# A change to a kernel

A Trainium2 kernel in Tile for eight cores. Each change is traced through the code before it is run; then its result is given, and at the end why.

## The inputs

From the reference program:

~~~python
kernel_name = 'mk_adj_resnorm_d2_adj_r2_9dc927'
~~~

The reference program's inputs, by name, type and shape, before any split over the cores:

~~~text
x: bfloat16 [4096, 128]
adj: bfloat16 [4096, 4096]
L0_gnn_gat_W: bfloat16 [3, 128, 128]
L0_gnn_gat_a: bfloat16 [3, 256, 1]
L0_gnn_edge_Wih: bfloat16 [384, 128]
L0_gnn_edge_Whh: bfloat16 [384, 128]
L0_gnn_edge_bih: bfloat16 [384]
L0_gnn_edge_bhh: bfloat16 [384]
L0_gnn_node_Wih: bfloat16 [384, 128]
L0_gnn_node_Whh: bfloat16 [384, 128]
L0_gnn_node_bih: bfloat16 [384]
L0_gnn_node_bhh: bfloat16 [384]
L1_gnn_W: bfloat16 [128, 128]
~~~

## The kernel

This version passes the check below.

~~~python
from contextlib import ExitStack
import concourse.bass as bass
from concourse import mybir
from concourse.masks import make_identity
BF = mybir.dt.bfloat16
F32 = mybir.dt.float32
ALU = mybir.AluOpType
AF = mybir.ActivationFunctionType
AX = mybir.AxisListType
PSUM = bass.MemoryType.PSUM
N, H, NH = 4096, 128, 3
RPC = N // 8
NT = RPC // 128
NJ = N // 128
KW = 32
HK = NH * KW
STEP = 64.0
SIG = 11.0
SHIFT = 34.74771391695638
FLOOR = 2.1e-14
TWO66 = float(2 ** 66)
EPS = 1e-5
def plan_tiles(n_y, n_p):
    ys = [int((k + 0.5) * NJ / n_y) for k in range(n_y)]
    rest = [j for j in range(NJ) if j not in ys]
    gap = (len(rest) - 5) / n_p
    pls = [rest[1 + int(k * gap)] for k in range(n_p)]
    kinds = {j: "Y" if j in ys else ("P" if j in pls else "S") for j in range(NJ)}
    act, dve, pool = 1.2, 2.2, 7.5
    steps, pend = [], []
    yq = list(ys)
    for j in rest:
        steps.append((act, 0, "E", j))
        act += 1.72
        pend.append((act, j))
    mq = list(pend)
    while mq or yq:
        ready = [m for m in mq if kinds[m[1]] == "S"]
        for m in [m for m in mq if kinds[m[1]] == "P"]:
            t = max(pool, m[0])
            steps.append((t, 1, "M", m[1]))
            pool = t + 3.1
            steps.append((pool, 2, "N", m[1]))
            mq.remove(m)
        if ready and (ready[0][0] <= dve or not yq):
            t = max(dve, ready[0][0])
            steps.append((t, 1, "M", ready[0][1]))
            dve = t + 0.9
            steps.append((dve, 2, "N", ready[0][1]))
            mq.remove(ready[0])
        elif yq:
            j = yq.pop(0)
            steps.append((dve, 1, "L", j))
            dve += 1.85
            steps.append((dve, 2, "N", j))
    steps.sort()
    return kinds, [(k, j) for _, _, k, j in steps]
def input_shard_spec():
    return {}
def kernel(tc, ins, outs):
    nc = tc.nc
    out = outs[0]
    adj, x = ins["adj"], ins["x"]
    pid = nc.partition_id()
    groups = [list(range(8))]
    kinds, steps = plan_tiles(13, 8)
    with ExitStack() as ctx:
        cst = ctx.enter_context(tc.tile_pool(name="cst", bufs=1))
        big = ctx.enter_context(tc.tile_pool(name="big", bufs=1))
        ps = ctx.enter_context(tc.tile_pool(name="ps", bufs=1, space=PSUM))
        ctx.enter_context(tc.manual_schedule())
        ph1 = ExitStack()
        natp = ph1.enter_context(tc.tile_pool(name="natp", bufs=1))
        def bank(b, nm, shape=(128, RPC), dt=F32):
            return ps.tile(list(shape), dt, tag=f"b{b}", name=nm)
        xb = [big.tile([128, 4, 128], BF, name=f"xb{r}") for r in range(8)]
        nat = [natp.tile([128, NT, 512], BF, name=f"nat{r}") for r in range(8)]
        def load_x(r, eng):
            blk = (pid + r) % 8
            eng.dma_start(out=xb[r][:], in_=x[bass.ds(blk * 512, 512), :].rearrange("(p t) h -> p t h", t=4))
        def load_adj(r, eng):
            blk = (pid + r) % 8
            return eng.dma_start(out=nat[r][:], in_=adj[bass.ds(pid * RPC, RPC), bass.ds(blk * 512, 512)].rearrange("(p t) c -> p t c", t=NT))
        rows = cst.tile([18, 128], BF, name="rows")
        gw = cst.tile([128, NH, 128], BF, name="gw")
        wn = cst.tile([128, 13, 128], BF, name="wn")
        epst = cst.tile([128, 1], F32, name="epst")
        scr = cst.tile([128, 1], F32, name="scr")
        load_x(0, nc.sync)
        for r in range(4):
            load_adj(r, nc.sync)
        nc.scalar.dma_start(out=rows[0:6, :], in_=ins["L0_gnn_gat_a"][:, :, :].rearrange("h (s f) o -> (h s) (f o)", s=2))
        nc.scalar.dma_start(out=gw[:], in_=ins["L0_gnn_gat_W"][:, :, :].rearrange("h k m -> k h m"))
        nc.vector.memset(epst[:], EPS)
        nc.scalar.activation(scr[:], epst[:], AF.Sign)
        for k, nm in enumerate(["edge_bih", "edge_bhh", "node_bih", "node_bhh"]):
            nc.scalar.dma_start(out=rows[6 + 3 * k:9 + 3 * k, :], in_=ins["L0_gnn_" + nm][:].rearrange("(g f) -> g f", g=3))
        idb = cst.tile([128, 128], BF, name="idb")
        idf = cst.tile([128, 128], F32, name="idf")
        nid = cst.tile([128, 128], BF, name="nid")
        kst = cst.tile([128, KW], F32, name="kst")
        ckp = cst.tile([128, KW], F32, name="ckp")
        onesb = cst.tile([128, 1], BF, name="onesb")
        make_identity(nc, idb[:])
        nc.gpsimd.iota(kst[:], [[1, KW]], base=0, channel_multiplier=0, allow_small_or_imprecise_dtypes=True)
        nc.vector.tensor_copy(idf[:], idb[:])
        nc.vector.tensor_scalar(nid[:], idb[:], -1.0, 1.0, ALU.mult, ALU.add)
        nc.vector.memset(onesb[:], 1.0)
        nc.vector.tensor_scalar(ckp[:], kst[:], STEP, SHIFT, ALU.mult, ALU.add)
        idv = idb[0:HK, 0:HK].rearrange("p (h k) -> p h k", h=NH)
        Dm = cst.tile([HK, NH, KW], BF, name="Dm")
        nc.gpsimd.memset(Dm[:], 0.0)
        nc.gpsimd.tensor_copy(Dm[:, :, 1:KW], idv[:, :, 0:KW - 1])
        nc.gpsimd.tensor_tensor(Dm[:, :, 0:KW - 1], Dm[:, :, 0:KW - 1], idv[:, :, 0:KW - 1], ALU.subtract)
        pk0 = cst.tile([HK, 1], F32, name="pk0")
        k31 = cst.tile([HK, 1], F32, name="k31")
        nc.vector.tensor_reduce(pk0[:], idv[:, :, 0], AX.X, ALU.add)
        nc.vector.tensor_reduce(k31[:], idv[:, :, KW - 1], AX.X, ALU.add)
        nc.vector.tensor_scalar(k31[:], k31[:], -1.0, 1.0, ALU.mult, ALU.add)
        hmk = cst.tile([HK, NH], F32, name="hmk")
        nc.gpsimd.memset(hmk[:], 0.0)
        for h in range(NH):
            nc.gpsimd.memset(hmk[32 * h:32 * h + 32, h:h + 1], 1.0)
        blk = cst.tile([HK, NH, 128], BF, name="blk")
        blc = cst.tile([HK, NH, 128], BF, name="blc")
        nc.gpsimd.tensor_copy(blk[:], hmk[:].unsqueeze(2).to_broadcast([HK, NH, 128]))
        nc.gpsimd.tensor_scalar(blc[:].rearrange("p h f -> p (h f)"), blk[:].rearrange("p h f -> p (h f)"), k31[:], None, ALU.mult)
        colp = bank(0, "colp", (128, 1024), BF)
        nc.tensor.transpose(colp[:, 0:6], rows[0:6, :], idb[0:6, 0:6])
        gwp = bank(2, "gwp", (128, 1024), BF)
        for h in range(NH):
            nc.tensor.transpose(gwp[:, h * 128:(h + 1) * 128], gw[:, h, :], idb[:])
        xtp = bank(1, "xtp", (128, 1024), BF)
        for t in range(4):
            nc.tensor.transpose(xtp[:, t * 128:(t + 1) * 128], xb[0][:, t, :], idb[:])
        acol = cst.tile([128, 6], BF, name="acol")
        nc.vector.tensor_copy(acol[:], colp[:, 0:6])
        gwT = cst.tile([128, NH, 128], BF, name="gwT")
        nc.vector.tensor_copy(gwT[:].rearrange("p a b -> p (a b)"), gwp[:, 0:384])
        xT = cst.tile([128, 512], BF, name="xT")
        nc.scalar.copy(xT[:], xtp[:, 0:512])
        wap = bank(3, "wap", (128, 6))
        for h in range(NH):
            nc.tensor.matmul(wap[:, 2 * h:2 * h + 2], lhsT=gwT[:, h, :], rhs=acol[:, 2 * h:2 * h + 2], start=True, stop=True)
        wab = cst.tile([128, 2, 6], BF, name="wab")
        nc.vector.tensor_copy(wab[:, 0, :], wap[:])
        nc.vector.tensor_tensor(wab[:, 1, :], wap[:], wab[:, 0, :], ALU.subtract)
        up = bank(4, "up", (128, NT, 12))
        for t in range(NT):
            nc.tensor.matmul(up[:, t, :], lhsT=xT[:, t * 128:(t + 1) * 128], rhs=wab[:].rearrange("p a b -> p (a b)"), start=True, stop=True)
        u32 = cst.tile([128, NT, 6], F32, name="u32")
        uo = cst.tile([128, NT, 2, 6], BF, name="uo")
        nc.vector.tensor_copy(u32[:], up[:, :, 0:6])
        nc.vector.tensor_tensor(u32[:], up[:, :, 6:12], u32[:], ALU.add)
        nc.vector.tensor_copy(uo[:, :, 0, :], u32[:])
        u_last = nc.vector.tensor_tensor(uo[:, :, 1, :], u32[:], uo[:, :, 0, :], ALU.subtract)
        ub_all = cst.tile([128, 16, NT * 12], BF, name="ub_all")
        with tc.collective(replica_groups=groups, shared_outs=[ub_all[:]], sems=1) as cc:
            (recv,) = cc.sems
            src = uo[:].rearrange("p t a b -> p (t a b)")
            inc = cc.remote_dma_broadcast_einops(ub_all[:, 0:8, :], src, remote_sem=recv, repeat="R p f -> S p R f")
            inc += cc.remote_dma_broadcast_einops(ub_all[:, 8:16, :], src, remote_sem=recv, repeat="R p f -> S p R f")
            cc.wait_inc(recv, inc, acquire=[ub_all[:]])
        ub = cst.tile([128, NJ, 12], BF, name="ub")
        for r in range(4, 8):
            d = load_adj(r, nc.sync)
            if r == 4:
                tc.add_manual_dep(d.ins, u_last.ins.name, mybir.DependencyInfo(mybir.DependencyClass.Sync, mybir.DependencyReason.DATA), reason="keep the queue short until u is sent")
        for k, nm in enumerate(["edge_Wih", "edge_Whh", "node_Wih", "node_Whh"]):
            nc.sync.dma_start(out=wn[:, 3 * k:3 * k + 3, :], in_=ins["L0_gnn_" + nm][:, :].rearrange("(p g) f -> p g f", g=3))
        nc.sync.dma_start(out=wn[:, 12, :], in_=ins["L1_gnn_W"][:, :])
        for r in range(1, 8):
            load_x(r, nc.sync)
        At = [big.tile([128, 2, RPC], BF, name=f"At{q}") for q in range(NJ // 2)]
        Pt = [big.tile([128, 2, RPC], BF, name=f"Pt{q}") for q in range(NJ // 2)]
        def At_(jt):
            return At[jt // 2][:, jt % 2, :]
        def Pt_(jt):
            return Pt[jt // 2][:, jt % 2, :]
        dnm = cst.tile([128, NT, 128], F32, name="dnm")
        dn = cst.tile([128, NT], F32, name="dn")
        dnp1 = cst.tile([128, NT], F32, name="dnp1")
        pu = bank(5, "pu", (128, NT, 12))
        def gather_u(r):
            for jj in range(4):
                jt = 4 * r + jj
                for t in range(NT):
                    nc.tensor.matmul(pu[:, t, :], lhsT=Pt_(jt)[:, t * 128:(t + 1) * 128], rhs=ub[:, jt, :], start=(jt == 0 and t == 0), stop=(jt == NJ - 1), skip_group_check=True)
        for r in range(8):
            natv = nat[r][:].rearrange("p t (q s) -> p t s q", s=4)
            if r == 0:
                for t in range(NT):
                    sq = natv[:, t, t, :]
                    nc.vector.tensor_tensor(dnm[:, t, :], sq, idb[:], ALU.mult)
                    nc.vector.tensor_tensor(sq, sq, nid[:], ALU.mult)
            for s in range(2):
                q = 2 * r + s
                tp = bank(q % 4, f"atp{q}", (128, 2, 512), BF)
                for b in range(2):
                    for t in range(NT):
                        nc.tensor.transpose(tp[:, b, t * 128:(t + 1) * 128], natv[:, t, 2 * s + b, :], idb[:])
                nc.vector.tensor_copy(At[q][:], tp[:])
                if q % 2 == 0 or q % 4 == 1:
                    nc.scalar.activation(Pt[q][:], tp[:], AF.Sign)
                else:
                    nc.vector.tensor_scalar(Pt[q][:], At[q][:], 0.0, None, ALU.is_gt)
            if r == 1:
                nc.vector.tensor_reduce(dn[:], dnm[:], AX.X, ALU.add)
                nc.vector.tensor_scalar(dnp1[:], dn[:], 1.0, None, ALU.add)
            if r == 4:
                nc.vector.tensor_copy(ub[:].rearrange("p j c -> p (j c)"), ub_all[:].rearrange("p a b -> p (a b)")[:, bass.ds(pid * (NT * 12), NJ * 12)])
            if r >= 4:
                gather_u(2 * (r - 4))
                if r < 7:
                    gather_u(2 * (r - 4) + 1)
        gather_u(7)
        e_own = cst.tile([128, NT, 6], F32, name="e_own")
        etmp = cst.tile([128, NT, 6], F32, name="etmp")
        nc.vector.tensor_copy(etmp[:], pu[:, :, 0:6])
        nc.vector.tensor_tensor(etmp[:], etmp[:], pu[:, :, 6:12], ALU.add)
        nc.vector.scalar_tensor_tensor(e_own[:], etmp[:], 0.2, etmp[:], ALU.mult, ALU.max)
        e_all = cst.tile([128, 16, NT * 6], F32, name="e_all")
        with tc.collective(replica_groups=groups, shared_outs=[e_all[:]], sems=1) as cc:
            (recv,) = cc.sems
            src = e_own[:].rearrange("p t s -> p (t s)")
            inc = cc.remote_dma_broadcast_einops(e_all[:, 0:8, :], src, remote_sem=recv, repeat="R p f -> S p R f")
            inc += cc.remote_dma_broadcast_einops(e_all[:, 8:16, :], src, remote_sem=recv, repeat="R p f -> S p R f")
            cc.wait_inc(recv, inc, acquire=[e_all[:]])
        mp = bank(2, "mp", (128, 1024), BF)
        nc.tensor.transpose(mp[:, 512:530], rows[:], idb[0:18, 0:18])
        dnh = cst.tile([128, NT], BF, name="dnh")
        nc.vector.tensor_copy(dnh[:], dn[:])
        for t in range(NT):
            nc.tensor.transpose(mp[:, t * 128:(t + 1) * 128], dnh[:, t:t + 1].to_broadcast([128, 128]), idb[:])
        bia = cst.tile([128, 12], F32, name="bia")
        nc.vector.tensor_copy(bia[:], mp[:, 518:530])
        dnb = cst.tile([128, RPC], BF, name="dnb")
        nc.vector.tensor_copy(dnb[:], mp[:, 0:512])
        brz = cst.tile([128, 2, 2], F32, name="brz")
        for g in range(2):
            nc.vector.tensor_tensor(brz[:, g, :], bia[:, 6 * g:6 * g + 2], bia[:, 6 * g + 3:6 * g + 5], ALU.add)
        wT = cst.tile([128, 13, 128], BF, name="wT")
        for k in range(4):
            tp = bank((0, 1, 3, 7)[k], f"wtp{k}", (128, 1024), BF)
            for g in range(3):
                nc.tensor.transpose(tp[:, g * 128:(g + 1) * 128], wn[:, 3 * k + g, :], idb[:])
            if k == 0:
                nc.tensor.transpose(tp[:, 384:512], wn[:, 12, :], idb[:])
            nc.scalar.copy(wT[:, 3 * k:3 * k + 3, :].rearrange("f a b -> f (a b)").rearrange("f (p g) -> f g p", g=3), tp[:, 0:384].rearrange("f (g p) -> f g p", g=3))
            if k == 0:
                nc.scalar.copy(wT[:, 12, :], tp[:, 384:512])
        hnp = bank(0, "hnp")
        nc.tensor.matmul(hnp[:], lhsT=wT[:, 11, :], rhs=xT[:], start=True, stop=True)
        hep = bank(1, "hep")
        nc.tensor.matmul(hep[:], lhsT=wT[:, 5, :], rhs=xT[:], start=True, stop=True)
        hn = cst.tile([128, RPC], BF, name="hn")
        he = cst.tile([128, RPC], BF, name="he")
        nc.scalar.activation(hn[:], hnp[:], AF.Identity, bias=bia[:, 11:12])
        nc.scalar.activation(he[:], hep[:], AF.Identity, bias=bia[:, 5:6])
        wgi = cst.tile([128, NH, 3, 128], BF, name="wgi")
        for h in range(NH):
            wp = bank((2, 3, 7)[h], f"wgp{h}", (128, 384))
            nc.tensor.matmul(wp[:], lhsT=gwT[:, h, :], rhs=wT[:, 6:9, :].rearrange("p a b -> p (a b)"), start=True, stop=True)
            nc.scalar.copy(wgi[:, h].rearrange("p a b -> p (a b)"), wp[:])
        nsp = bank(4, "nsp")
        for jt in range(NJ):
            nc.tensor.matmul(nsp[:], lhsT=xb[jt // 4][:, jt % 4, :], rhs=At_(jt), start=(jt == 0), stop=(jt == NJ - 1))
        nsT = cst.tile([128, RPC], BF, name="nsT")
        nc.scalar.copy(nsT[:], nsp[:])
        dg = cst.tile([128, NT, 128], BF, name="dg")
        efl = e_all[:].rearrange("p a b -> p (a b)")
        em1 = cst.tile([128, NH], F32, name="em1")
        emx = cst.tile([128, NH], F32, name="emx")
        nc.vector.tensor_reduce(em1[:], efl[:, 0:192].rearrange("p (j h s) -> p s h j", s=2, h=NH)[:, 0], AX.X, ALU.max)
        emp = bank(7, "emp", (128, NH, 128))
        for h in range(NH):
            nc.tensor.transpose(emp[:, h, :], em1[:, h:h + 1].to_broadcast([128, 128]), idf[:])
        ej = cst.tile([128, NJ, 6], F32, name="ej")
        nc.vector.tensor_copy(ej[:].rearrange("p a b -> p (a b)"), efl[:, bass.ds(pid * (NT * 6), 8 * NT * 6)])
        nc.vector.tensor_reduce(emx[:], emp[:], AX.X, ALU.max)
        epj = ej[:].rearrange("p j (h s) -> p s j h", s=2)[:, 0]
        xe = cst.tile([128, NJ, NH], F32, name="xe")
        nc.vector.tensor_tensor(xe[:], epj, emx[:].unsqueeze(1).to_broadcast([128, NJ, NH]), ALU.subtract)
        sw = bank(6, "sw", (HK, RPC))
        wpool = ph1.enter_context(tc.tile_pool(name="wpool", bufs=3))
        wTy = {}
        for c in range(8):
            arg = wpool.tile([128, 4 * NH, KW], F32, tag="arg", name=f"arg{c}")
            ww = wpool.tile([128, 4, HK], BF, tag="ww", name=f"ww{c}")
            xec = xe[:, 4 * c:4 * c + 4, :].rearrange("p j h -> p (j h)")
            nc.vector.tensor_tensor(arg[:], xec.unsqueeze(2).to_broadcast([128, 4 * NH, KW]), ckp[:].unsqueeze(1).to_broadcast([128, 4 * NH, KW]), ALU.add)
            nc.vector.tensor_scalar(arg[:], arg[:], SHIFT, None, ALU.min)
            nc.scalar.activation(ww[:].rearrange("p j k -> p (j k)"), arg[:].rearrange("p j k -> p (j k)"), AF.Exp)
            yj = [b for b in range(4) if kinds[4 * c + b] == "Y"]
            if yj:
                wtp = bank((7, 5)[c % 2], f"wyp{c}", (128, 1024), BF)
                wT4 = big.tile([HK, len(yj), 128], BF, name=f"wT4_{c}")
            for b in range(4):
                jt = 4 * c + b
                nc.tensor.matmul(sw[:], lhsT=ww[:, b, :], rhs=Pt_(jt), start=(jt == 0), stop=(jt == NJ - 1))
                if b in yj:
                    k = yj.index(b)
                    nc.tensor.transpose(wtp[0:HK, k * 128:(k + 1) * 128], ww[:, b, :], idb[:])
                    wTy[jt] = wT4[:, k, :]
            if yj:
                nc.scalar.activation(wT4[:].rearrange("p a b -> p (a b)"), wtp[0:HK, 0:len(yj) * 128], AF.Copy, scale=1.0 / TWO66)
        eb = cst.tile([128, NJ, NH], F32, name="eb")
        nc.vector.tensor_scalar(eb[:], xe[:], SIG, None, ALU.subtract)
        pr, pz, pi = bank(3, "epr"), bank(5, "epz"), bank(4, "epi")
        for k, pp in ((0, pr), (1, pz)):
            nc.tensor.matmul(pp[:], lhsT=wT[:, 3 + k, :], rhs=xT[:], start=True, stop=False)
            nc.tensor.matmul(pp[:], lhsT=wT[:, k, :], rhs=nsT[:], start=False, stop=True)
        ind = cst.tile([HK, RPC], BF, name="ind")
        nc.vector.tensor_scalar(ind[:], sw[:], FLOOR, None, ALU.is_le)
        lsb = [bank(h, f"lsb{h}") for h in range(NH)]
        for h in range(NH):
            nc.tensor.matmul(lsb[h][:], lhsT=blc[:, h, :], rhs=ind[:], start=True, stop=True)
        ohp = bank(7, "ohp", (HK, RPC))
        nc.tensor.matmul(ohp[:], lhsT=Dm[:].rearrange("p h k -> p (h k)"), rhs=ind[:], start=True, stop=True)
        er = cst.tile([128, RPC], BF, name="er")
        ez = cst.tile([128, RPC], BF, name="ez")
        en = cst.tile([128, RPC], BF, name="en")
        ed = cst.tile([128, RPC], BF, name="ed")
        dE = cst.tile([128, RPC], BF, name="dE")
        nc.tensor.matmul(pi[:], lhsT=wT[:, 2, :], rhs=nsT[:], start=True, stop=False)
        nc.scalar.activation(er[:], pr[:], AF.Sigmoid, bias=brz[:, 0, 0:1])
        nc.scalar.activation(ez[:], pz[:], AF.Sigmoid, bias=brz[:, 0, 1:2])
        OH = cst.tile([HK, RPC], BF, name="OH")
        nc.vector.tensor_scalar(OH[:], ohp[:], pk0[:], None, ALU.add)
        nc.vector.tensor_tensor(ed[:], he[:], er[:], ALU.mult)
        nc.tensor.matmul(pi[:], lhsT=idb[:], rhs=ed[:], start=False, stop=True)
        Sc = cst.tile([HK, RPC], F32, name="Sc")
        nc.vector.tensor_scalar(Sc[:], sw[:], 1e-14, NH / TWO66, ALU.max, ALU.mult)
        ph1.close()
        late = ctx.enter_context(tc.tile_pool(name="late", bufs=1))
        wk = ctx.enter_context(tc.tile_pool(name="wk", bufs=1))
        rS = cst.tile([HK, RPC], F32, name="rS")
        rH = cst.tile([HK, RPC], BF, name="rH")
        rL = cst.tile([HK, RPC], BF, name="rL")
        nc.vector.reciprocal(rS[:], Sc[:])
        nc.gpsimd.tensor_tensor(rS[:], rS[:], OH[:], ALU.mult)
        nc.gpsimd.tensor_copy(rH[:], rS[:])
        nc.gpsimd.tensor_tensor(rL[:], rS[:], rH[:], ALU.subtract)
        na = [bank(3 + h, f"na{h}") for h in range(NH)]
        nyb = nE = 0
        Ts, Es = {}, {}
        cnt = {"ES": 0, "EP": 0, "TS": 0, "TP": 0, "TY": 0}
        nN = sum(1 for k, _ in steps if k == "N")
        seen = 0
        def slot(cls, nm):
            i = cnt[cls]
            cnt[cls] += 1
            return wk.tile([128, NH, RPC], BF, tag=f"{cls}{i % 3}", name=f"{cls}_{nm}")
        for kd, jt in steps:
            if kd == "E":
                E = Es[jt] = slot("E" + kinds[jt], jt)
                for h in range(NH):
                    nc.scalar.activation(E[:, h, :], lsb[h][:], AF.Sigmoid, bias=eb[:, jt, h:h + 1], scale=STEP)
                nE += 1
                if nE == 1:
                    nc.scalar.activation(en[:], pi[:], AF.Tanh, bias=bia[:, 2:3])
                    nc.gpsimd.tensor_tensor(dE[:], xT[:], en[:], ALU.subtract)
                    nc.gpsimd.tensor_tensor(dE[:], dE[:], ez[:], ALU.mult)
                    nc.gpsimd.tensor_tensor(dE[:], dE[:], en[:], ALU.add)
                    nc.gpsimd.tensor_tensor(dE[:], dE[:], dnb[:], ALU.mult)
            elif kd == "L":
                T = Ts[jt] = slot("TY", jt)
                for h in range(NH):
                    yp = bank(6 + nyb % 2, f"y{jt}_{h}")
                    nyb += 1
                    nc.tensor.matmul(yp[:], lhsT=wTy[jt][32 * h:32 * h + 32, :], rhs=OH[32 * h:32 * h + 32, :], start=True, stop=True)
                    nc.vector.tensor_tensor(T[:, h, :], yp[:], At_(jt), ALU.mult)
            elif kd == "M":
                T = Ts[jt] = slot("T" + kinds[jt], jt)
                eng = nc.gpsimd if kinds[jt] == "P" else nc.vector
                eng.tensor_tensor(T[:], Es[jt][:], At_(jt).unsqueeze(1).to_broadcast([128, NH, RPC]), ALU.mult)
            else:
                for h in range(NH):
                    nc.tensor.matmul(na[h][:], lhsT=xb[jt // 4][:, jt % 4, :], rhs=Ts[jt][:, h, :], start=(seen == 0), stop=(seen == nN - 1))
                seen += 1
        for t in range(NT):
            nc.gpsimd.tensor_scalar(dg[:, t, :], idb[:], dnp1[:, t:t + 1], None, ALU.mult)
        rb = [bank((6, 7, 0)[h], f"rb{h}") for h in range(NH)]
        nab = cst.tile([128, NH, RPC], BF, name="nab")
        rSb = late.tile([128, NH, RPC], F32, name="rSb")
        for h in range(NH):
            nc.tensor.matmul(rb[h][:], lhsT=blk[:, h, :], rhs=rH[:], start=True, stop=False)
            nc.tensor.matmul(rb[h][:], lhsT=blk[:, h, :], rhs=rL[:], start=False, stop=True)
        for h in range(NH):
            nc.scalar.copy(rSb[:, h, :], rb[h][:])
        for h in range(NH):
            nc.vector.tensor_tensor(nab[:, h, :], na[h][:], rSb[:, h, :], ALU.mult)
        pr, pz, pi = bank(1, "npr"), bank(2, "npz"), bank(6, "npi")
        rsp = bank(7, "rsp", (128, NT))
        def row_sums(j0, j1):
            for jt in range(j0, j1):
                for t in range(NT):
                    nc.tensor.matmul(rsp[:, t:t + 1], lhsT=At_(jt)[:, t * 128:(t + 1) * 128], rhs=onesb[:], start=(jt == 0 and t == 0), stop=(jt == NJ - 1), skip_group_check=True)
        for k, pp in ((0, pr), (1, pz)):
            nc.tensor.matmul(pp[:], lhsT=wT[:, 9 + k, :], rhs=xT[:], start=True, stop=False)
        row_sums(0, 6)
        for h in range(NH):
            for k, pp in ((0, pr), (2, pi), (1, pz)):
                nc.tensor.matmul(pp[:], lhsT=wgi[:, h, k, :], rhs=nab[:, h, :], start=(k == 2 and h == 0), stop=(k < 2 and h == NH - 1))
        row_sums(6, 12)
        nr = cst.tile([128, RPC], BF, name="nr")
        nz = cst.tile([128, RPC], BF, name="nz")
        nn = cst.tile([128, RPC], BF, name="nn")
        nd = cst.tile([128, RPC], BF, name="nd")
        A1 = cst.tile([128, RPC], BF, name="A1")
        B1 = cst.tile([128, RPC], BF, name="B1")
        T1 = cst.tile([128, RPC], BF, name="T1")
        nc.scalar.activation(nr[:], pr[:], AF.Sigmoid, bias=brz[:, 1, 0:1])
        nc.scalar.activation(nz[:], pz[:], AF.Sigmoid, bias=brz[:, 1, 1:2])
        nc.vector.tensor_tensor(nd[:], nr[:], hn[:], ALU.mult)
        nc.tensor.matmul(pi[:], lhsT=idb[:], rhs=nd[:], start=False, stop=True)
        row_sums(12, NJ)
        nc.scalar.activation(nn[:], pi[:], AF.Tanh, bias=bia[:, 8:9])
        nc.vector.tensor_tensor(nz[:], nz[:], dnb[:], ALU.mult)
        nc.vector.tensor_tensor(B1[:], dnb[:], nz[:], ALU.subtract)
        nc.vector.tensor_tensor(A1[:], nz[:], xT[:], ALU.mult)
        vp = bank(3, "vp", (128, NT, 128))
        parts = [xT, dE, A1, T1]
        def vpart(m):
            for t in range(NT):
                nc.tensor.matmul(vp[:, t, :], lhsT=parts[m][:, t * 128:(t + 1) * 128], rhs=idb[:], start=(m == 0 and t == 0), stop=(m == 3), skip_group_check=True)
        for m in range(3):
            vpart(m)
        nc.vector.tensor_tensor(T1[:], B1[:], nn[:], ALU.mult)
        vpart(3)
        rsum = cst.tile([128, NT], F32, name="rsum")
        rinv = cst.tile([128, NT], F32, name="rinv")
        nc.vector.tensor_tensor(rsum[:], rsp[:], dnp1[:], ALU.add)
        nc.vector.reciprocal(rinv[:], rsum[:])
        dis = cst.tile([128, NT], F32, name="dis")
        sqr = cst.tile([128, NT], F32, name="sqr")
        nc.scalar.sqrt(dis[:], rinv[:])
        nc.scalar.sqrt(sqr[:], rsum[:])
        def stats(v, ts, nm):
            st = cst.tile([128, NT, 6], F32, name="st" + nm)
            mv = cst.tile([128, NT, 2], F32, name="mv" + nm)
            for t in ts:
                nc.vector.bn_stats(st[:, t, :], v(t))
            for t in ts:
                nc.vector.bn_aggr(mv[:, t, :], st[:, t, :])
            return mv
        mv = stats(lambda t: vp[:, t, :], range(NT), "a")
        rs = cst.tile([128, NT], F32, name="rs")
        rsd = cst.tile([128, NT], F32, name="rsd")
        rsx = cst.tile([128, NT], F32, name="rsx")
        nc.scalar.activation(rs[:].unsqueeze(2), mv[:, :, 1:2], AF.Sqrt, bias=epst[:])
        nc.vector.reciprocal(rs[:], rs[:])
        nc.vector.tensor_tensor(rsd[:], rs[:], dis[:], ALU.mult)
        nc.vector.tensor_tensor(rsx[:], rs[:], sqr[:], ALU.mult)
        y = cst.tile([128, NT, 128], BF, name="y")
        xd = cst.tile([128, NT, 128], F32, name="xd")
        for t in range(NT):
            nc.vector.tensor_scalar(y[:, t, :], vp[:, t, :], mv[:, t, 0:1], rsd[:, t:t + 1], ALU.subtract, ALU.mult)
        for t in range(NT):
            nc.vector.tensor_scalar(xd[:, t, :], vp[:, t, :], mv[:, t, 0:1], rsx[:, t:t + 1], ALU.subtract, ALU.mult)
        d2 = cst.tile([128, NT], F32, name="d2")
        nc.vector.tensor_tensor(d2[:], dis[:], dis[:], ALU.mult)
        yall = late.tile([128, 8, NT * 128], BF, name="yall")
        with tc.collective(replica_groups=groups, shared_outs=[yall[:]], sems=1) as cc:
            (recv,) = cc.sems
            inc = cc.remote_dma_broadcast_einops(yall[:], y[:].rearrange("p t f -> p (t f)"), remote_sem=recv, repeat="R p f -> S p R f")
            cc.wait_inc(recv, inc, acquire=[yall[:]])
        yfl = yall[:].rearrange("p a b -> p (a b)")
        zps, recvs = [], []
        oall = [late.tile([128, 8, 256], BF, name=f"oall{f}") for f in range(2)]
        ohf = [cst.tile([128, 2, 128], BF, name=f"o{f}") for f in range(2)]
        u = cst.tile([128, NT, 128], F32, name="u")
        zb = cst.tile([128, RPC], BF, name="zb")
        rs2 = cst.tile([128, NT], F32, name="rs2")
        vs = cst.tile([128, NT], F32, name="vs")
        outv = out[:, :].rearrange("(r p t) f -> p r t f", r=8, t=NT)
        for f in range(2):
            zp = bank(4 + f, f"zp{f}", (128, 256))
            ts = (2 * f, 2 * f + 1)
            cols = slice(256 * f, 256 * f + 256)
            for t in ts:
                nc.tensor.matmul(zp[:, (t - 2 * f) * 128:(t - 2 * f + 1) * 128], lhsT=y[:, t, :], rhs=dg[:, t, :], start=(t == 2 * f), stop=False, skip_group_check=True)
            for r in range(8):
                blk = (pid + r) % 8
                for t in range(4):
                    jt = 4 * r + t
                    nc.tensor.matmul(zp[:], lhsT=yfl[:, bass.ds(blk * 512 + t * 128, 128)], rhs=At_(jt)[:, cols], start=False, stop=(jt == NJ - 1), skip_group_check=True)
            nc.scalar.copy(zb[:, cols], zp[:])
            op = bank(f, f"op{f}", (128, 2, 128))
            for t in ts:
                nc.tensor.matmul(op[:, t - 2 * f, :], lhsT=zb[:, t * 128:(t + 1) * 128], rhs=wT[:, 12, :], start=True, stop=True)
            fs = slice(2 * f, 2 * f + 2)
            nc.vector.scalar_tensor_tensor(u[:, fs, :], op[:], 0.0, xd[:, fs, :], ALU.max, ALU.add)
            mv2 = stats(lambda t: u[:, t, :], ts, f"b{f}")
            nc.vector.tensor_tensor(vs[:, fs].unsqueeze(2), mv2[:, fs, 1:2], d2[:, fs].unsqueeze(2), ALU.mult)
            nc.scalar.activation(rs2[:, fs], vs[:, fs], AF.Sqrt, bias=epst[:])
            nc.vector.reciprocal(rs2[:, fs], rs2[:, fs])
            nc.vector.tensor_tensor(rs2[:, fs], rs2[:, fs], dis[:, fs], ALU.mult)
            for t in ts:
                nc.vector.tensor_scalar(ohf[f][:, t - 2 * f, :], u[:, t, :], mv2[:, t, 0:1], rs2[:, t:t + 1], ALU.subtract, ALU.mult)
        with tc.collective(replica_groups=groups, shared_outs=[oall[0][:], oall[1][:]], sems=2) as cc:
            for f in range(2):
                inc = cc.remote_dma_broadcast_einops(oall[f][:], ohf[f][:].rearrange("p t f -> p (t f)"), remote_sem=cc.sems[f], repeat="R p f -> S p R f")
                cc.wait_inc(cc.sems[f], inc, acquire=[oall[f][:]])
                nc.sync.dma_start(out=outv[:, :, 2 * f:2 * f + 2, :], in_=oall[f][:].rearrange("p r (t f) -> p r t f", f=128))
~~~

## The check

Each version is built for the chip and then run in the instruction-level simulator with its race detector on. The run must end, and the outputs must be finite and agree with the reference within bounds. A version can fail by a data race, a semaphore race, a deadlock, NaN or inf, wrong values, a read of memory that it has not written, or a refusal by the build. The simulator fills memory that was never written with NaN and refuses most reads of bytes that still belong to an earlier tile. Tile gives a tile its slot at its first write; tiles of one tag take their slots in the order in which the code first writes them, while other ready work may be reordered; a deadlock over slots is found when the kernel is built.

## Change 1, to the kernel above

~~~diff
--- before.py
+++ after.py
@@ -21,40 +21,86 @@
 TWO66 = float(2 ** 66)
 EPS = 1e-5
 def plan_tiles(n_y, n_p):
-    ys = [int((k + 0.5) * NJ / n_y) for k in range(n_y)]
+    ys = [int((k + 0.3) * NJ / n_y) for k in range(n_y)]
     rest = [j for j in range(NJ) if j not in ys]
     gap = (len(rest) - 5) / n_p
     pls = [rest[1 + int(k * gap)] for k in range(n_p)]
     kinds = {j: "Y" if j in ys else ("P" if j in pls else "S") for j in range(NJ)}
-    act, dve, pool = 1.2, 2.2, 7.5
-    steps, pend = [], []
-    yq = list(ys)
-    for j in rest:
-        steps.append((act, 0, "E", j))
-        act += 1.72
-        pend.append((act, j))
-    mq = list(pend)
-    while mq or yq:
-        ready = [m for m in mq if kinds[m[1]] == "S"]
-        for m in [m for m in mq if kinds[m[1]] == "P"]:
-            t = max(pool, m[0])
-            steps.append((t, 1, "M", m[1]))
-            pool = t + 3.1
-            steps.append((pool, 2, "N", m[1]))
-            mq.remove(m)
-        if ready and (ready[0][0] <= dve or not yq):
-            t = max(dve, ready[0][0])
-            steps.append((t, 1, "M", ready[0][1]))
-            dve = t + 0.9
-            steps.append((dve, 2, "N", ready[0][1]))
-            mq.remove(ready[0])
-        elif yq:
-            j = yq.pop(0)
-            steps.append((dve, 1, "L", j))
-            dve += 1.85
-            steps.append((dve, 2, "N", j))
-    steps.sort()
-    return kinds, [(k, j) for _, _, k, j in steps]
+    lat = 0.15
+    act, dve, pool, pe = 1.3, 1.6, 7.5, 0.0
+    steps = []
+    e_q = list(rest)
+    e_done, t_ready, bank_free = {}, [], [1.0, 1.0]
+    l_q = [(j, h) for j in ys for h in range(NH)]
+    y_q = []
+    m_s, m_p = [], []
+    es_free, ep_free = [0.0] * 3, [0.0] * 3
+    left = NJ * NH
+    while left:
+        cand = []
+        if e_q:
+            j = e_q[0]
+            fr = ep_free if kinds[j] == "P" else es_free
+            if fr:
+                cand.append((max(act, fr[0]), 0, "E", j))
+        if m_p:
+            cand.append((max(pool, m_p[0][0]), 1, "MP", m_p[0][1]))
+        dv = []
+        if m_s:
+            dv.append((max(dve, m_s[0][0]), 0, "MS", m_s[0][1]))
+        if y_q:
+            dv.append((max(dve, y_q[0][0]), 0 if len(m_s) < 2 else 1, "Y", y_q[0][1]))
+        if dv:
+            dv.sort(key=lambda c: (c[0], c[1] if c[2] == "Y" else 0.5))
+            cand.append((dv[0][0], 2, dv[0][2], dv[0][3]))
+        pv = []
+        if l_q and bank_free:
+            pv.append((max(pe, bank_free[0]), 0, "L", l_q[0]))
+        if t_ready:
+            t_ready.sort()
+            pv.append((max(pe, t_ready[0][0]), 1, "N", t_ready[0][1]))
+        if pv:
+            pv.sort(key=lambda c: (c[0], c[1]))
+            cand.append((pv[0][0], 3, pv[0][2], pv[0][3]))
+        cand.sort(key=lambda c: (c[0], c[1]))
+        t, _, k, v = cand[0]
+        if k == "E":
+            e_q.pop(0)
+            (ep_free if kinds[v] == "P" else es_free).pop(0)
+            for h in range(NH):
+                steps.append(("E", v, h))
+            act = t + 3 * 0.571
+            (m_p if kinds[v] == "P" else m_s).append((act + lat, v))
+        elif k == "MP":
+            m_p.pop(0)
+            steps.append(("M", v, 0))
+            pool = t + 3.05
+            ep_free.append(pool + lat)
+            t_ready += [(pool + lat, (v, h)) for h in range(NH)]
+        elif k == "MS":
+            m_s.pop(0)
+            steps.append(("M", v, 0))
+            dve = t + 0.87
+            es_free.append(dve + lat)
+            t_ready += [(dve + lat, (v, h)) for h in range(NH)]
+        elif k == "Y":
+            y_q.pop(0)
+            steps.append(("Y",) + v)
+            dve = t + 0.602
+            bank_free.append(dve + lat)
+            t_ready.append((dve + lat, v))
+        elif k == "L":
+            l_q.pop(0)
+            bank_free.pop(0)
+            steps.append(("L",) + v)
+            pe = t + 0.2
+            y_q.append((pe + lat, v))
+        else:
+            t_ready.pop(0)
+            steps.append(("N",) + v)
+            pe = t + 0.265
+            left -= 1
+    return kinds, steps
 def input_shard_spec():
     return {}
 def kernel(tc, ins, outs):
@@ -164,12 +210,13 @@
         ub = cst.tile([128, NJ, 12], BF, name="ub")
         for r in range(4, 8):
             d = load_adj(r, nc.sync)
+            load_x(r - 3, nc.sync)
             if r == 4:
                 tc.add_manual_dep(d.ins, u_last.ins.name, mybir.DependencyInfo(mybir.DependencyClass.Sync, mybir.DependencyReason.DATA), reason="keep the queue short until u is sent")
         for k, nm in enumerate(["edge_Wih", "edge_Whh", "node_Wih", "node_Whh"]):
             nc.sync.dma_start(out=wn[:, 3 * k:3 * k + 3, :], in_=ins["L0_gnn_" + nm][:, :].rearrange("(p g) f -> p g f", g=3))
         nc.sync.dma_start(out=wn[:, 12, :], in_=ins["L1_gnn_W"][:, :])
-        for r in range(1, 8):
+        for r in range(5, 8):
             load_x(r, nc.sync)
         At = [big.tile([128, 2, RPC], BF, name=f"At{q}") for q in range(NJ // 2)]
         Pt = [big.tile([128, 2, RPC], BF, name=f"Pt{q}") for q in range(NJ // 2)]
@@ -186,6 +233,10 @@
                 jt = 4 * r + jj
                 for t in range(NT):
                     nc.tensor.matmul(pu[:, t, :], lhsT=Pt_(jt)[:, t * 128:(t + 1) * 128], rhs=ub[:, jt, :], start=(jt == 0 and t == 0), stop=(jt == NJ - 1), skip_group_check=True)
+        nsp = bank(4, "nsp")
+        def gather_x(j0, j1):
+            for jt in range(j0, j1):
+                nc.tensor.matmul(nsp[:], lhsT=xb[jt // 4][:, jt % 4, :], rhs=At_(jt), start=(jt == 0), stop=(jt == NJ - 1))
         for r in range(8):
             natv = nat[r][:].rearrange("p t (q s) -> p t s q", s=4)
             if r == 0:
@@ -205,14 +256,16 @@
                 else:
                     nc.vector.tensor_scalar(Pt[q][:], At[q][:], 0.0, None, ALU.is_gt)
             if r == 1:
+                nc.vector.tensor_copy(ub[:].rearrange("p j c -> p (j c)"), ub_all[:].rearrange("p a b -> p (a b)")[:, bass.ds(pid * (NT * 12), NJ * 12)])
+            if r == 3:
                 nc.vector.tensor_reduce(dn[:], dnm[:], AX.X, ALU.add)
                 nc.vector.tensor_scalar(dnp1[:], dn[:], 1.0, None, ALU.add)
-            if r == 4:
-                nc.vector.tensor_copy(ub[:].rearrange("p j c -> p (j c)"), ub_all[:].rearrange("p a b -> p (a b)")[:, bass.ds(pid * (NT * 12), NJ * 12)])
-            if r >= 4:
-                gather_u(2 * (r - 4))
-                if r < 7:
-                    gather_u(2 * (r - 4) + 1)
+            if r >= 2:
+                gather_u(r - 2)
+            if r >= 6:
+                gather_x(0 if r == 6 else 5, 5 if r == 6 else 8)
+        gather_u(6)
+        gather_x(8, 12)
         gather_u(7)
         e_own = cst.tile([128, NT, 6], F32, name="e_own")
         etmp = cst.tile([128, NT, 6], F32, name="etmp")
@@ -262,19 +315,16 @@
             wp = bank((2, 3, 7)[h], f"wgp{h}", (128, 384))
             nc.tensor.matmul(wp[:], lhsT=gwT[:, h, :], rhs=wT[:, 6:9, :].rearrange("p a b -> p (a b)"), start=True, stop=True)
             nc.scalar.copy(wgi[:, h].rearrange("p a b -> p (a b)"), wp[:])
-        nsp = bank(4, "nsp")
-        for jt in range(NJ):
-            nc.tensor.matmul(nsp[:], lhsT=xb[jt // 4][:, jt % 4, :], rhs=At_(jt), start=(jt == 0), stop=(jt == NJ - 1))
-        nsT = cst.tile([128, RPC], BF, name="nsT")
-        nc.scalar.copy(nsT[:], nsp[:])
         dg = cst.tile([128, NT, 128], BF, name="dg")
         efl = e_all[:].rearrange("p a b -> p (a b)")
         em1 = cst.tile([128, NH], F32, name="em1")
         emx = cst.tile([128, NH], F32, name="emx")
         nc.vector.tensor_reduce(em1[:], efl[:, 0:192].rearrange("p (j h s) -> p s h j", s=2, h=NH)[:, 0], AX.X, ALU.max)
-        emp = bank(7, "emp", (128, NH, 128))
+        emp = bank(0, "emp", (128, NH, 128))
+        gather_x(12, 16)
         for h in range(NH):
             nc.tensor.transpose(emp[:, h, :], em1[:, h:h + 1].to_broadcast([128, 128]), idf[:])
+        gather_x(16, 26)
         ej = cst.tile([128, NJ, 6], F32, name="ej")
         nc.vector.tensor_copy(ej[:].rearrange("p a b -> p (a b)"), efl[:, bass.ds(pid * (NT * 6), 8 * NT * 6)])
         nc.vector.tensor_reduce(emx[:], emp[:], AX.X, ALU.max)
@@ -282,53 +332,69 @@
         xe = cst.tile([128, NJ, NH], F32, name="xe")
         nc.vector.tensor_tensor(xe[:], epj, emx[:].unsqueeze(1).to_broadcast([128, NJ, NH]), ALU.subtract)
         sw = bank(6, "sw", (HK, RPC))
-        wpool = ph1.enter_context(tc.tile_pool(name="wpool", bufs=3))
-        wTy = {}
-        for c in range(8):
-            arg = wpool.tile([128, 4 * NH, KW], F32, tag="arg", name=f"arg{c}")
-            ww = wpool.tile([128, 4, HK], BF, tag="ww", name=f"ww{c}")
-            xec = xe[:, 4 * c:4 * c + 4, :].rearrange("p j h -> p (j h)")
-            nc.vector.tensor_tensor(arg[:], xec.unsqueeze(2).to_broadcast([128, 4 * NH, KW]), ckp[:].unsqueeze(1).to_broadcast([128, 4 * NH, KW]), ALU.add)
-            nc.vector.tensor_scalar(arg[:], arg[:], SHIFT, None, ALU.min)
-            nc.scalar.activation(ww[:].rearrange("p j k -> p (j k)"), arg[:].rearrange("p j k -> p (j k)"), AF.Exp)
-            yj = [b for b in range(4) if kinds[4 * c + b] == "Y"]
+        wpool = ph1.enter_context(tc.tile_pool(name="wpool", bufs=4))
+        wTy, args, wws, wtps = {}, {}, {}, {}
+        CH = [(0, 2), (2, 4)] + [(4 * c, 4 * c + 4) for c in range(1, 8)]
+        nC = len(CH)
+        def w_arg(c):
+            j0, j1 = CH[c]
+            n = (j1 - j0) * NH
+            arg = args[c] = wpool.tile([128, 4 * NH, KW], F32, tag="arg", name=f"arg{c}")
+            xec = xe[:, j0:j1, :].rearrange("p j h -> p (j h)")
+            nc.vector.tensor_tensor(arg[:, 0:n], xec.unsqueeze(2).to_broadcast([128, n, KW]), ckp[:].unsqueeze(1).to_broadcast([128, n, KW]), ALU.add)
+            nc.vector.tensor_scalar(arg[:, 0:n], arg[:, 0:n], SHIFT, None, ALU.min)
+        def w_exp(c):
+            n = (CH[c][1] - CH[c][0]) * HK
+            ww = wws[c] = wpool.tile([128, 4, HK], BF, tag="ww", name=f"ww{c}")
+            nc.scalar.activation(ww[:].rearrange("p j k -> p (j k)")[:, 0:n], args[c][:].rearrange("p j k -> p (j k)")[:, 0:n], AF.Exp)
+        def w_mm(c):
+            j0, j1 = CH[c]
+            yj = [jt for jt in range(j0, j1) if kinds[jt] == "Y"]
             if yj:
-                wtp = bank((7, 5)[c % 2], f"wyp{c}", (128, 1024), BF)
+                wtps[c] = bank((7, 5)[c % 2], f"wyp{c}", (128, 1024), BF)
+            for jt in range(j0, j1):
+                nc.tensor.matmul(sw[:], lhsT=wws[c][:, jt - j0, :], rhs=Pt_(jt), start=(jt == 0), stop=(jt == NJ - 1))
+            for k, jt in enumerate(yj):
+                nc.tensor.transpose(wtps[c][0:HK, k * 128:(k + 1) * 128], wws[c][:, jt - j0, :], idb[:])
+        def w_tab(c):
+            j0, j1 = CH[c]
+            yj = [jt for jt in range(j0, j1) if kinds[jt] == "Y"]
+            if yj:
                 wT4 = big.tile([HK, len(yj), 128], BF, name=f"wT4_{c}")
-            for b in range(4):
-                jt = 4 * c + b
-                nc.tensor.matmul(sw[:], lhsT=ww[:, b, :], rhs=Pt_(jt), start=(jt == 0), stop=(jt == NJ - 1))
-                if b in yj:
-                    k = yj.index(b)
-                    nc.tensor.transpose(wtp[0:HK, k * 128:(k + 1) * 128], ww[:, b, :], idb[:])
+                nc.scalar.activation(wT4[:].rearrange("p a b -> p (a b)"), wtps[c][0:HK, 0:len(yj) * 128], AF.Copy, scale=1.0 / TWO66)
+                for k, jt in enumerate(yj):
                     wTy[jt] = wT4[:, k, :]
-            if yj:
-                nc.scalar.activation(wT4[:].rearrange("p a b -> p (a b)"), wtp[0:HK, 0:len(yj) * 128], AF.Copy, scale=1.0 / TWO66)
+        for c in range(nC + 2):
+            if c < nC:
+                w_arg(c)
+                w_exp(c)
+                w_mm(c)
+            if c >= 2:
+                w_tab(c - 2)
         eb = cst.tile([128, NJ, NH], F32, name="eb")
         nc.vector.tensor_scalar(eb[:], xe[:], SIG, None, ALU.subtract)
+        gather_x(26, NJ)
+        nsT = cst.tile([128, RPC], BF, name="nsT")
+        ind = cst.tile([HK, RPC], BF, name="ind")
+        nc.vector.tensor_scalar(ind[:], sw[:], FLOOR, None, ALU.is_le)
+        nc.scalar.copy(nsT[:], nsp[:])
+        lsb = [bank(h, f"lsb{h}") for h in range(NH)]
+        for h in range(NH):
+            nc.tensor.matmul(lsb[h][:], lhsT=blc[:, h, :], rhs=ind[:], start=True, stop=True)
+        ohp = bank(7, "ohp", (HK, RPC))
+        nc.tensor.matmul(ohp[:], lhsT=Dm[:].rearrange("p h k -> p (h k)"), rhs=ind[:], start=True, stop=True)
         pr, pz, pi = bank(3, "epr"), bank(5, "epz"), bank(4, "epi")
         for k, pp in ((0, pr), (1, pz)):
             nc.tensor.matmul(pp[:], lhsT=wT[:, 3 + k, :], rhs=xT[:], start=True, stop=False)
             nc.tensor.matmul(pp[:], lhsT=wT[:, k, :], rhs=nsT[:], start=False, stop=True)
-        ind = cst.tile([HK, RPC], BF, name="ind")
-        nc.vector.tensor_scalar(ind[:], sw[:], FLOOR, None, ALU.is_le)
-        lsb = [bank(h, f"lsb{h}") for h in range(NH)]
-        for h in range(NH):
-            nc.tensor.matmul(lsb[h][:], lhsT=blc[:, h, :], rhs=ind[:], start=True, stop=True)
-        ohp = bank(7, "ohp", (HK, RPC))
-        nc.tensor.matmul(ohp[:], lhsT=Dm[:].rearrange("p h k -> p (h k)"), rhs=ind[:], start=True, stop=True)
+        nc.tensor.matmul(pi[:], lhsT=wT[:, 2, :], rhs=nsT[:], start=True, stop=False)
         er = cst.tile([128, RPC], BF, name="er")
         ez = cst.tile([128, RPC], BF, name="ez")
         en = cst.tile([128, RPC], BF, name="en")
         ed = cst.tile([128, RPC], BF, name="ed")
         dE = cst.tile([128, RPC], BF, name="dE")
-        nc.tensor.matmul(pi[:], lhsT=wT[:, 2, :], rhs=nsT[:], start=True, stop=False)
-        nc.scalar.activation(er[:], pr[:], AF.Sigmoid, bias=brz[:, 0, 0:1])
-        nc.scalar.activation(ez[:], pz[:], AF.Sigmoid, bias=brz[:, 0, 1:2])
         OH = cst.tile([HK, RPC], BF, name="OH")
         nc.vector.tensor_scalar(OH[:], ohp[:], pk0[:], None, ALU.add)
-        nc.vector.tensor_tensor(ed[:], he[:], er[:], ALU.mult)
-        nc.tensor.matmul(pi[:], lhsT=idb[:], rhs=ed[:], start=False, stop=True)
         Sc = cst.tile([HK, RPC], F32, name="Sc")
         nc.vector.tensor_scalar(Sc[:], sw[:], 1e-14, NH / TWO66, ALU.max, ALU.mult)
         ph1.close()
@@ -337,47 +403,52 @@
         rS = cst.tile([HK, RPC], F32, name="rS")
         rH = cst.tile([HK, RPC], BF, name="rH")
         rL = cst.tile([HK, RPC], BF, name="rL")
-        nc.vector.reciprocal(rS[:], Sc[:])
-        nc.gpsimd.tensor_tensor(rS[:], rS[:], OH[:], ALU.mult)
+        nc.gpsimd.tensor_tensor(rS[:], OH[:], Sc[:], ALU.divide)
         nc.gpsimd.tensor_copy(rH[:], rS[:])
         nc.gpsimd.tensor_tensor(rL[:], rS[:], rH[:], ALU.subtract)
         na = [bank(3 + h, f"na{h}") for h in range(NH)]
         nyb = nE = 0
         Ts, Es = {}, {}
-        cnt = {"ES": 0, "EP": 0, "TS": 0, "TP": 0, "TY": 0}
-        nN = sum(1 for k, _ in steps if k == "N")
-        seen = 0
+        cnt = {}
+        nN = {h: 0 for h in range(NH)}
+        depth = {"TS": 4, "TY": 4, "TP": 3, "ES": 3, "EP": 3}
+        yps = {}
         def slot(cls, nm):
-            i = cnt[cls]
-            cnt[cls] += 1
-            return wk.tile([128, NH, RPC], BF, tag=f"{cls}{i % 3}", name=f"{cls}_{nm}")
-        for kd, jt in steps:
+            i = cnt.get(cls, 0)
+            cnt[cls] = i + 1
+            return wk.tile([128, NH, RPC], BF, tag=f"{cls}{i % depth[cls]}", name=f"{cls}_{nm}")
+        for kd, jt, h in steps:
             if kd == "E":
-                E = Es[jt] = slot("E" + kinds[jt], jt)
-                for h in range(NH):
-                    nc.scalar.activation(E[:, h, :], lsb[h][:], AF.Sigmoid, bias=eb[:, jt, h:h + 1], scale=STEP)
+                if h == 0:
+                    Es[jt] = slot("E" + kinds[jt], jt)
+                nc.scalar.activation(Es[jt][:, h, :], lsb[h][:], AF.Sigmoid, bias=eb[:, jt, h:h + 1], scale=STEP)
                 nE += 1
-                if nE == 1:
+                if nE == 3:
+                    nc.scalar.activation(er[:], pr[:], AF.Sigmoid, bias=brz[:, 0, 0:1])
+                    nc.vector.tensor_tensor(ed[:], he[:], er[:], ALU.mult)
+                    nc.tensor.matmul(pi[:], lhsT=idb[:], rhs=ed[:], start=False, stop=True)
+                    nc.scalar.activation(ez[:], pz[:], AF.Sigmoid, bias=brz[:, 0, 1:2])
+                if nE == 6:
                     nc.scalar.activation(en[:], pi[:], AF.Tanh, bias=bia[:, 2:3])
                     nc.gpsimd.tensor_tensor(dE[:], xT[:], en[:], ALU.subtract)
                     nc.gpsimd.tensor_tensor(dE[:], dE[:], ez[:], ALU.mult)
                     nc.gpsimd.tensor_tensor(dE[:], dE[:], en[:], ALU.add)
                     nc.gpsimd.tensor_tensor(dE[:], dE[:], dnb[:], ALU.mult)
             elif kd == "L":
-                T = Ts[jt] = slot("TY", jt)
-                for h in range(NH):
-                    yp = bank(6 + nyb % 2, f"y{jt}_{h}")
-                    nyb += 1
-                    nc.tensor.matmul(yp[:], lhsT=wTy[jt][32 * h:32 * h + 32, :], rhs=OH[32 * h:32 * h + 32, :], start=True, stop=True)
-                    nc.vector.tensor_tensor(T[:, h, :], yp[:], At_(jt), ALU.mult)
+                yps[jt, h] = bank(6 + nyb % 2, f"y{jt}_{h}")
+                nyb += 1
+                nc.tensor.matmul(yps[jt, h][:], lhsT=wTy[jt][32 * h:32 * h + 32, :], rhs=OH[32 * h:32 * h + 32, :], start=True, stop=True)
+            elif kd == "Y":
+                if h == 0:
+                    Ts[jt] = slot("TY", jt)
+                nc.vector.tensor_tensor(Ts[jt][:, h, :], yps[jt, h][:], At_(jt), ALU.mult)
             elif kd == "M":
-                T = Ts[jt] = slot("T" + kinds[jt], jt)
+                Ts[jt] = slot("T" + kinds[jt], jt)
                 eng = nc.gpsimd if kinds[jt] == "P" else nc.vector
-                eng.tensor_tensor(T[:], Es[jt][:], At_(jt).unsqueeze(1).to_broadcast([128, NH, RPC]), ALU.mult)
+                eng.tensor_tensor(Ts[jt][:], Es[jt][:], At_(jt).unsqueeze(1).to_broadcast([128, NH, RPC]), ALU.mult)
             else:
-                for h in range(NH):
-                    nc.tensor.matmul(na[h][:], lhsT=xb[jt // 4][:, jt % 4, :], rhs=Ts[jt][:, h, :], start=(seen == 0), stop=(seen == nN - 1))
-                seen += 1
+                nc.tensor.matmul(na[h][:], lhsT=xb[jt // 4][:, jt % 4, :], rhs=Ts[jt][:, h, :], start=(nN[h] == 0), stop=(nN[h] == NJ - 1))
+                nN[h] += 1
         for t in range(NT):
             nc.gpsimd.tensor_scalar(dg[:, t, :], idb[:], dnp1[:, t:t + 1], None, ALU.mult)
         rb = [bank((6, 7, 0)[h], f"rb{h}") for h in range(NH)]
~~~

### Trace

1. Hunks in order.
 - `plan_tiles`: Y tiles shift to `(k + 0.3)`. A new event simulation emits `(kind, jt, h)` steps.
 - Loads: `load_x(r - 3)` is interleaved with `load_adj`, and `range(5, 8)` follows.
 - `gather_x` splits the `nsp` sum (bank 4). The `ub` copy moves to r == 1, `dn` to r == 3, and `gather_u` starts at r == 2.
 - `emp` moves from bank 7 to bank 0.
 - The weights are pipelined in 9 chunks, with `wpool` bufs 4 and `wyp` in banks 7/5.
 - `ind`, `lsb` and `ohp` move before epr/epz/epi. `er`, `ez` and `ed` move into the loop.
 - `rS` becomes a GpSimd divide.
 - `wk` depths become TS 4, TY 4, the rest 3. L and Y are split, and N runs per head.

2. Loads. r = 4..7 gives `load_x` 1..4, then 5..7, and block 0 was loaded earlier. All eight `xb` are written before any `gather_x` reads them, and Tile tracks these reads.

3. `nsp` ranges: 0-5 at r = 6, 5-8 at r = 7, then 8-12, 12-16, 16-26, 26-32. Each of 32 tiles appears once, with `start` at 0 and `stop` at 31. Could another group in bank 4 clear the bits between? `up` was consumed before the first broadcast, and `epi` comes after `nc.scalar.copy(nsT[:], nsp[:])`. The Trainium skill's PSUM page limits the clearing to one bank, so `emp`, `sw` and the transposes elsewhere cannot touch the sum.

4. `gather_u`: r = 2..7 gives 0..5, then 6 and 7. `ub` is copied at r = 1, before the first read. DVE then waits on the u broadcast early. Its source, ending at `u_last`, precedes that point on every core, so no core's send depends on DVE work behind the wait.

5. `emp` in bank 0: `hnp` is read by `hn` earlier, `emx` reads `emp`, and `lsb0` follows. It takes 3*128*4 = 1536 bytes, within a bank.

6. Chunks. `CH` is (0,2), (2,4), (4,8) ... (28,32). The Y tiles are 0, 3, 5, 8, 10, 13, 15, 17, 20, 22, 25, 27, 30, so every chunk has one or two. For c = 0, n is 6 in `arg` and 192 in `ww`, and `wws[c][:, jt - j0, :]` reads columns 0..191 only. In a full chunk n is 12 and 384. No unwritten column is read.

7. Does bank reuse here lock? At c = 2, `w_mm(2)` opens `wyp2` in bank 7 while `w_tab(0)`, the reader of `wyp0`, is written after it. The first transpose of chunk 2 must wait for that reader. ACT runs exp(2), then tab(0). exp(2) needs `arg2` from DVE and a free `ww` slot (4 slots). tab(0) needs only the transposes of chunk 0. Nothing on ACT before tab(0) needs `wyp2`, so PE's wait ends.

8. The same for c = 8: `wyp8` waits for tab(6), which follows exp(8). exp(8) needs a `ww` slot from `ww4`, whose matmuls and transposes are earlier on PE. tab(7) and tab(8) then run at c = 9 and 10, before `ohp` and `epz` take banks 7 and 5. No cycle exists in the engine orders. How `manual_schedule` treats a slot opened ahead of its predecessor's last reader is not printed. Slots follow first writes and ready work on another engine may go ahead, which admits this order.

9. `ind` reads `sw` after the last matmul with `stop`. epr/epz open bank 3, free since `wgp1`, and bank 5. `epi` opens bank 4 after `nsT`. These orders hold.

10. `na[0..2]` take banks 3, 4, 5, where `pr`, `pi` and `pz` still live in the loop. Does an N come before their readers? By hand: L at 1.0 and 1.2; E tile 1 at 1.3 (three entries, so nE reaches 3 and `er`, `ed`, the `pi` matmul and `ez` are written); Y at 1.6 and 2.202; L at 2.352; N h = 0 at 2.552. Bank 3's reader `er` is already written.

11. Next: Y at 2.804, and L at 2.954 takes PE to 3.154. The second E is at 1.3 + 1.713 = 3.013, the first N with h = 1 at 3.154. So nE = 6, and `en`, which reads `pi`, is written before `na[1]`'s first matmul. The margin is small, but the list is fixed when the kernel is built. h = 2 needs a Y ending near 3.406, later still.

12. L banks: index n uses bank 6 + n%2. `bank_free` begins with two entries and gains one per Y, so L n is listed after Y n-2. `y_q` and `l_q` are FIFO, which matches the rotation. Banks 6 and 7 start free because `Sc` and `OH` have read `sw` and `ohp`.

13. E slots: `es_free` and `ep_free` gain an entry per M, so depth 3 is respected. T depths are not modelled. PE carries about 96*0.265 + 39*0.2 = 33.2 units and DVE about 39*0.602 + 11*0.87 = 33.0. N is taken in ready order, and a backlog near 2 units is plausible. Tile k+4 of TY starts at least 3 tiles of 1.8 units after tile k ends. Four S tiles are paced by E's of 1.71 each. TP has 3.05 per tile. N for tile k therefore comes first.

14. Accumulation counts: every h gets 32 N steps, with `nN[h]` 0 at `start` and 31 at `stop`. `seen` is gone and nothing reads it later.

15. `nc.gpsimd.tensor_tensor(rS[:], OH[:], Sc[:], ALU.divide)`: all SBUF, so the rule against GpSimd on PSUM is kept. `Sc` is floored positive, so no division by zero arises. The Trainium skill does not say whether this engine takes divide; nothing printed forbids it. The value equals OH times the reciprocal.

16. Space after `ph1` closes, per partition. `big`: 8192 + 32768 + 32768 + 3328 = 77056. `late`: 6144 + 8192 + 8192 = 22528. `wk`: 17*3072 = 52224. `cst`, padded to 32: 24 tiles of 1024 (24576), five of 2048 (10240), named mid-size tiles 23232, small ones 1600, giving 59648. The sum is 211456 against about 212,800, leaving about 1,300. It fits narrowly. During `ph1` the total is 59648 + 77056 + 32768 + 9216 = 178688.

17. Weighing. No certain fault is found. The riskiest new access is `w_mm(c)` opening a bank that `w_tab(c-2)` still reads; it closes because `w_tab` needs only earlier PE work. Next are the space margin of about 1,300 bytes and the order of `en` before `na[1]`, both of which come out right. The forecast is a pass, with a build refusal or slot deadlock as the leading alternatives.

Verdict before the run: it passes the check (chance of passing: 77 in 100).

### Result

The version was refused by the build.

~~~text
AssertionError: tensor_tensor on nc.gpsimd: divide with in0 dt.bfloat16, in1 dt.float32 and out dt.float32 has no Pool-engine datapath: with a floating-point out the Pool engine runs only pow, or add, subtract and mult on floating-point inputs (neuron-cc: NCC_IBIR766 "the Pool engine only supports pow/add/subtract/mult for float TensorTensor", or NCC_IXCG966 / NCC_IXCG083 when in0 is a 32- or 64-bit integer); use nc.vector.tensor_tensor
~~~

## Trying a fix

The message says that the Pool engine has no divide for a `tensor_tensor` with a floating-point out; it runs only pow, or add, subtract and mult on floating-point inputs. Its in0 bfloat16 is `OH`, its in1 float32 is `Sc` and its out float32 is `rS`, so the line is `nc.gpsimd.tensor_tensor(rS[:], OH[:], Sc[:], ALU.divide)`, with which the change replaced a reciprocal and a multiply. Step 15 weighed this line and let it stand. A repair has to form OH / Sc with supported operations. A reciprocal of `Sc` on VectorE and a float multiply by `OH` on GpSimd do so, exactly as in the passing kernel, and leave the multiply off VectorE. The other GpSimd `tensor_tensor` lines use only add, subtract and mult, so no other line shares the slip.

~~~diff
--- before.py
+++ after.py
@@ -404,5 +404,6 @@
         rH = cst.tile([HK, RPC], BF, name="rH")
         rL = cst.tile([HK, RPC], BF, name="rL")
-        nc.gpsimd.tensor_tensor(rS[:], OH[:], Sc[:], ALU.divide)
+        nc.vector.reciprocal(rS[:], Sc[:])
+        nc.gpsimd.tensor_tensor(rS[:], rS[:], OH[:], ALU.mult)
         nc.gpsimd.tensor_copy(rH[:], rS[:])
         nc.gpsimd.tensor_tensor(rL[:], rS[:], rH[:], ALU.subtract)
~~~

Both operations and their types stood in the passing kernel, `Sc` is positive, and no tile is added, so the refusal goes away without a new space cost. The build stopped before the step loop, whose bank and slot order is therefore untested. The recounted total of 211456 bytes against about 212,800 fits, and `en` is written before `na[1]` takes bank 4. A slot deadlock or a tighter space limit remains the main risk; a pass is likelier. Chance of passing: 82 in 100.

The patched version passed the check.

The pass confirms that the divide was what the build refused and that the rest of the change holds in the simulator; the patched version was not run on a chip. The patch cures the fault for the check. It adds no tile and gives up only the single Pool divide: the reciprocal is back on VectorE, while the multiply stays on Pool. The message also points to `nc.vector.tensor_tensor` for the divide, which no run tested.

## Why change 1 failed

The deciding rule comes from the build's message: whether the Pool engine runs a `tensor_tensor` depends on the ALU operation together with the operand and output dtypes. All three operands lie in SBUF, as Pool requires; values and schedule do not enter into this refusal. Before the change these lines were protected because the quotient was split: the reciprocal ran on VectorE, and Pool received only a float multiply.

On a chip. The build refuses this version, so no program exists and nothing reaches a chip.

The trace in hindsight. Step 15 visited the right line and closed it wrongly with "nothing printed forbids it". Absence of a rule was taken as permission. What the step did check, that the operands lie in SBUF, that the divisor is positive and that the value is the same, is true but does not show that Pool runs the operation.

Before the run the printed code gave a warning, though no proof: every other Pool `tensor_tensor` uses subtract, mult or add, and the passing kernel placed the reciprocal on `nc.vector` although the three operations after it ran on Pool. The restriction itself had to be known from the builder.

Step 17 then named the bank reuse, the narrow space margin and the order of `en` as the main risks and omitted the divide. All three stand unchanged in the patched version, which passed. The Y list, chunk counts, schedule times and space sum of the trace recount correctly.

To carry over. When a change moves arithmetic to GpSimd or merges two operations there, check the ALU op together with the operand and output dtypes against what the Pool engine runs: for a `tensor_tensor` with a floating-point output, the message allows pow, or add, subtract and mult on floating-point inputs, and not divide.
